# A change to a kernel

A Trainium2 kernel in raw Bass. Each change is traced through the code before it is run; then its result is given, and at the end why.

## The inputs

From the reference program:

~~~python
kernel_name = 'mk_vit_tower_cls_d1_tok_img1024_r4_6bd7bc'
~~~

The reference program's inputs, by name, type and shape:

~~~text
x: float32 [8, 5, 128, 128]
cls_tok: float32 [1, 1, 256]
L0_tok_W: float32 [320, 256]
L0_tok_gamma: float32 [256]
L0_attn_w_qkv: float32 [768, 256]
L0_attn_w_out: float32 [256, 256]
L0_attn_b_out: float32 [256]
L0_ffn_gamma: float32 [256]
L0_ffn_beta: float32 [256]
L0_ffn_router_w: float32 [8, 256]
L0_ffn_W1: float32 [8, 256, 1024]
L0_ffn_W2: float32 [8, 1024, 256]
~~~

## The kernel

This version passes the check below. Parts that the changes do not touch are left out, as marked.

~~~python
from contextlib import ExitStack
import concourse.bass as bass
import numpy as np
from concourse import mybir
F32 = mybir.dt.float32
BF16 = mybir.dt.bfloat16
I32 = mybir.dt.int32
ALU = mybir.AluOpType
ACT = mybir.ActivationFunctionType
AX = mybir.AxisListType
P = 128
B, C, IMG = 8, 5, 128
PATCH = 8
GRID = IMG // PATCH
D = 256
NTOK = GRID * GRID + 1
ROWS = B * NTOK
HEADS, HD = 16, 16
E, F = 8, 1024
KC = D // P
FT = 107
NFEAT = C * PATCH * PATCH
CUT = [0, FT, NFEAT - FT]
TT = NTOK + 1
OC = (TT + 31) // 32 * 32
KT = TT // 3
BANK = 512
TILES = GRID
EPS = 1e-5
TEMP = 1.5
SLOTS = (2 * ROWS + E * (P - 1)) // P
QPART = [0, 0, 1, 1, 0, 2]
KPART = [0, 1, 0, 1, 2, 0]
SPLIT = HD * len(QPART)
MROWS = 3
LEAD = 8
INIT = 7
PRE = 2
LOADS = 2 * len(QPART)
T_VM, T_DUMMY, T_IDHI, T_IDLO, T_VALID, T_INV, T_DESC, T_J128, T_I128, T_I40, T_RESET = (
    0, 1, 2, 19, 36, 53, 70, 78, 95, 223, 263)
T_END = T_RESET + E * 17
def shape_tables():
# ... lines 44 to 49 left out
    sin = (np.sin(ang)[lane % (HD // 2)] * sign[:, None]).astype(np.float32)
    eye = np.eye(P, dtype=np.float32)
    tri = np.triu(np.ones((P, P), np.float32), 1)
    tab = np.zeros((P, T_END), np.float32)
# ... lines 54 to 68 left out
    tab[:, T_RESET:T_END] = np.tile(np.arange(17) != 0, E)
    return cos, sin, eye, tri, tab
class Steps:
    def __init__(self, eng, sem, apart=None):
        self.eng, self.sem, self.n, self.turn, self.apart = eng, sem, 0, 0, apart
    def done(self, ins, apart=None):
        ins.then_inc(self.sem, 1)
        self.n += 1
        wait(self.eng, self.sem, self.turn + self.n, apart or self.apart)
    def enter(self, turn, per):
        self.turn, self.start, self.per = turn * per, self.n, per
    def leave(self, turns):
        assert self.n - self.start == self.per, (self.n, self.start, self.per)
        self.n, self.turn = self.start + self.per * turns, 0
def wait(eng, sem, value, apart=None):
    if not isinstance(value, int) or value > 0:
        eng.wait_ge(sem, value)
        if apart is not None and not isinstance(value, int):
            eng.sem_inc(apart, 1)
def vit_block(nc, x, cls_tok, tok_w, tok_gamma, w_qkv, w_out, b_out, f_gamma, f_beta, router_w, w1, w2,
              cos_in, sin_in, eye_in, tri_in, tab_in, out):
    ctx = ExitStack()
    base = [(nc.sbuf_base + 63) // 64 * 64]
    def at(name, shape, dt, offset):
        return nc.alloc_sbuf_tensor_at(name, shape, dt, offset=offset)
    def size(shape, dt):
        n = 1
        for s in shape[1:]:
            n *= s
        return (n * (2 if dt == BF16 else 4) + 31) // 32 * 32
    class Region:
        def __init__(self, start):
            self.end = start
        def add(self, name, shape, dt=F32):
            t = at(name, shape, dt, self.end)
            self.end += size(shape, dt)
            return t
    with ctx:
        keep = Region(base[0])
        h_tok = keep.add("h_tok", [P, 17, D])
        eye = keep.add("eye", [P, P])
        eyeb = keep.add("eyeb", [P, P], BF16)
        trib = keep.add("trib", [P, P], BF16)
        onesb = keep.add("onesb", [P, P], BF16)
        tab = keep.add("tab", [P, T_END])
        gam_t = keep.add("gam_t", [P, D])
        bout = keep.add("bout", [P, D])
        gam_f = keep.add("gam_f", [P, D])
# ... lines 117 to 151 left out
        tri_f = su.add("tri_f", [P, P])
        wt = su.add("wt", [FT, 3, D])
        xs = su.add("xs", [P, 2, NFEAT])
        xt = su.add("xt", [FT, 2, 3, P])
        zs = su.add("zs", [P, 2, D])
        assert su.end <= ao.end
# ... lines 158 to 190 left out
        W_EXPERT = KC * F * 4
# ... lines 192 to 197 left out
        EARLY = range(first, first + 3)
        OVER_AO = range(first)
        BEHIND = range(first + 3, E)
# ... lines 201 to 218 left out
        mneg = ov.add("mneg", [KT, 2, 3, 4])
        mres = ov.add("mres", [KT, 3, 4])
        mpt = ov.add("mpt", [KT, 2, 3, 3, 4], BF16)
        mtb = ov.add("mtb", [12, 2, TT], BF16)
        assert ov.end <= nc.sbuf_usable_end
        s_ps = ctx.enter_context(nc.psum_tensor("s_ps", [P, 2 * BANK], F32))
        st_ps = [ctx.enter_context(nc.psum_tensor(f"st_ps{i}", [P, 2 * BANK], F32)) for i in range(2)]
        o_ps = ctx.enter_context(nc.psum_tensor("o_ps", [P, BANK], F32))
        m_ps = ctx.enter_context(nc.psum_tensor("m_ps", [P, BANK], F32))
        bank = [s_ps[:, 0:BANK], s_ps[:, BANK:], st_ps[0][:, 0:BANK], st_ps[0][:, BANK:],
                st_ps[1][:, 0:BANK], st_ps[1][:, BANK:], o_ps[:, :], m_ps[:, :]]
        split_rows = nc.dram_tensor("split_rows", [3, 4, P, TT], BF16).ap()
        xn_rows = nc.dram_tensor("xn_rows", [ROWS, D], F32).ap()
        xn_tiles = xn_rows[0:TILES * P].rearrange("(p w) d -> p w d", w=TILES)
        def sem(name):
            return ctx.enter_context(nc.semaphore(name))
        sp_passed, pool_passed, dve_passed = sem("sp_passed"), sem("pool_passed"), sem("dve_passed")
        tok_in = sem("tok_in")
        warm_ready = sem("warm_ready")
        raw_in = sem("raw_in")
        small_in = sem("small_in")
        w_early_in = sem("w_early_in")
        w_late_in = sem("w_late_in")
        pool_step, dve_step, act_step = sem("pool_step"), sem("dve_step"), sem("act_step")
        setup_ready = sem("setup_ready")
        setup_read = sem("setup_read")
        raw_ready = sem("raw_ready")
        init_done = sem("init_done")
        pt_cleared, qs_cleared = sem("pt_cleared"), sem("qs_cleared")
        xs_ready, tok_turned, xt_ready, tok_proj, h_raw = (
            sem("xs_ready"), sem("tok_turned"), sem("xt_ready"), sem("tok_proj"), sem("h_raw"))
        bn1_done, bn2_done, normed, gamma_done = sem("bn1_done"), sem("bn2_done"), sem("normed"), sem("gamma_done")
        stats1, stats2, rstd1, rstd2 = sem("stats1"), sem("stats2"), sem("rstd1"), sem("rstd2")
        z_ready, z_turned, zt_written = sem("z_ready"), sem("z_turned"), sem("zt_written")
        zt_done = sem("zt_done")
        proj_ready, rot_in, x_ready, p1_ready, r_ready, p2_ready, rot_done = (
            sem("proj_ready"), sem("rot_in"), sem("x_ready"), sem("p1_ready"), sem("r_ready"),
# ... lines 256 to 263 left out
        st_ready, exp_done, pv_done, o_read, ob_ready, norm_done = (
            sem("st_ready"), sem("exp_done"), sem("pv_done"), sem("o_read"), sem("ob_ready"), sem("norm_done"))
        bias_added = sem("bias_added")
        oa_ready, op_ready, h1_ready, u_ready, xa_ready, xg_done = (
            sem("oa_ready"), sem("op_ready"), sem("h1_ready"), sem("u_ready"), sem("xa_ready"), sem("xg_done"))
        bn3_done, bn4_done = sem("bn3_done"), sem("bn4_done")
        stats3, stats4, rstd3, rstd4 = sem("stats3"), sem("stats4"), sem("rstd3"), sem("rstd4")
        base_ready, xn_ready, xn_turned, xnt_ready, lg_ready, lg_read = (
            sem("base_ready"), sem("xn_ready"), sem("xn_turned"), sem("xnt_ready"), sem("lg_ready"), sem("lg_read"))
        xn_out, acc_out = [sem("xn_out0"), sem("xn_out1")], sem("acc_out")
        ro_d, ex_ready, mask_ready, rank_ready, oh_ready, wp_ready, wv_ready, list_ready, route_done = (
            sem("ro_d"), sem("ex_ready"), sem("mask_ready"), sem("rank_ready"), sem("oh_ready"),
            sem("wp_ready"), sem("wv_ready"), sem("list_ready"), sem("route_done"))
        xg_in = [sem("xg_in0"), sem("xg_in1")]
        x_turned, xgt_ready, w1_ready, g1_ready, silu_done, g2_ready, y_ready, y_added = (
            sem("x_turned"), sem("xgt_ready"), sem("w1_ready"), sem("g1_ready"), sem("silu_done"),
            sem("g2_ready"), sem("y_ready"), sem("y_added"))
        gid_ready = sem("gid_ready")
        TOK_DMAS = 8 + 3 + 3
        RAW_DMAS = 4
        SMALL_DMAS = 6
        zt_b = zt[:, :, :].rearrange("p k (b t) -> p k b t", t=TT)
        zt_grid = zt_b[:, :, :, 1:NTOK].rearrange("p k b (h w) -> p k b h w", w=GRID)
        at_b = attn_t[:, :, :].rearrange("p g (b t) -> p g b t", t=TT)
        at_grid = at_b[:, :, :, 1:NTOK].rearrange("p g b (h w) -> p g b h w", w=GRID)
        def has_s_kind(kind, j):
            return kind != "first" if j < LEAD else kind != "last"
        def s_of(b, j):
            return (b, j + LEAD) if j < LEAD else (b + 1, j - LEAD)
        def misc_uses(b, kind):
            uses = []
            if kind != "first":
                uses += [(1, "mt", b, 1), (5, "mt", b, 2), (9, "mt", b, 3)]
            if kind == "loop":
                uses += [(0, "p", b + 2, 0), (4, "p", b + 2, 1), (8, "p", b + 2, 2), (12, "p", b + 2, 3)]
            if kind != "last":
                uses += [(13, "mt", b + 1, 0)]
            if kind in ("loop", "short"):
                uses += [(6, "v", b + 1, 0), (10, "v", b + 1, 1), (14, "v", b + 1, 2)]
            return sorted(uses, key=lambda u: u[0])
        def read_of(use):
            _, what, b, n = use
            s, per = {"p": (rot_in, 4), "v": (v_written, 3), "mt": (mt_copied, 4)}[what]
            return s, b * per + n + 1
        def before(b, kind):
            if kind == "first":
                return (0, "v", 0, 2)
            if isinstance(b, int) and b == 0:
                return (13, "mt", 0, 0)
            return (14, "v", b, 2)
        FIRST_BANKS = [[2, 3, 4, 5], [0, 1, 6, 7]]
        PASSES = (B - 4) // 2
# ... lines 316 to 328 left out
        def has_before(b):
            return not isinstance(b, int) or b > 0
        STEP0, STEP_PASSES = 3, 2
        OH_CUTS = ((0, 9), (9, 17), (17, 26), (26, 34))
        def all_steps(eng, body, step=None, per=0):
            for s in range(STEP0):
                body(s, s % 2)
            with eng.Fori(0, STEP_PASSES, 1) as i:
                if step is not None:
                    step.enter(i, 2 * per)
                body(2 * i + STEP0, STEP0 % 2)
                body(2 * i + (STEP0 + 1), (STEP0 + 1) % 2)
                if step is not None:
                    step.leave(STEP_PASSES)
            for s in range(STEP0 + 2 * STEP_PASSES, 12):
                body(s, s % 2)
        def some(w, count=TILES):
            return not isinstance(w, int) or 0 <= w < count
        def rows(w):
            return B if isinstance(w, int) and w == TILES else P
        def pair_end(pair):
            return min(2 * pair + 2, TILES + 1) if isinstance(pair, int) else 2 * pair + 2
        def tile_pairs(eng, t0, t1, body):
            if t0 < 2:
                body(t0, t0 % 2)
                body(t0 + 1, (t0 + 1) % 2)
                t0 += 2
            if t0 < t1:
                with eng.Fori(0, (t1 - t0) // 2, 1) as i:
                    body(2 * i + t0, t0 % 2)
                    body(2 * i + (t0 + 1), (t0 + 1) % 2)
        ot_b = ot[:, :].rearrange("p (c i) -> p c i", i=32)
        oq_b = oq[:, :].rearrange("p (c i) -> p c i", i=32)
        block = ctx.enter_context(nc.Block())
        @block.sync
        def _(sp):
            for b in range(B):
                sp.dma_start(xin[b * GRID:(b + 1) * GRID, :, :, :].rearrange("p (c r) w q -> p c (r w q)", c=C),
                             x[b].rearrange("c (h r) w -> h c (r w)", r=PATCH)).then_inc(tok_in, 16)
            sp.dma_start(wt[:, 0, :], tok_w[0:FT, :]).then_inc(tok_in, 16)
            sp.dma_start(wt[:, 1, :], tok_w[FT:2 * FT, :]).then_inc(tok_in, 16)
            sp.wait_ge(init_done, 1)
            sp.dma_start(wt[1:FT, 2, :], tok_w[2 * FT:NFEAT, :]).then_inc(tok_in, 16)
            w1_v = w1.rearrange("e (k p) f -> p e k f", p=P)
            w2_v = w2.rearrange("e (k p) d -> p e k d", p=P)
            for e in EARLY:
                sp.dma_start(w1_sb[:, e, :, :], w1_v[:, e, :, :]).then_inc(w_early_in, 16)
            def store_split(bb):
                wait(sp, rot_done, 4 * (bb + 1), apart=sp_passed)
                wait(sp, stack_in, 16 * LOADS * bb)
                sp.dma_start(split_rows.rearrange("r c p t -> p r c t"), parts[:, :, :, :]).then_inc(split_out, 16)
            def load_stack(bb, par, cold):
                wait(sp, split_out, 16 * (bb + 1), apart=sp_passed)
                if not cold:
                    wait(sp, st_ready, HEADS * (bb - 1) + 1)
                    wait(sp, s_ready, HEADS * (bb - 1) + 1)
                for dst, c0, pick in ((qs, 0, QPART), (ks, 2, KPART)):
                    src = split_rows[:, c0:c0 + 2, :, :].rearrange("r c (h i) t -> r i (c h) t", i=HD)
                    for r, part in enumerate(pick):
                        sp.dma_start(dst[r * HD:(r + 1) * HD, par, :, :], src[part]).then_inc(stack_in, 16)
            def max_rows(bb, par, g):
                wait(sp, mt_copied, 4 * bb + g + 1)
                for r in range(MROWS):
                    sp.dma_start(qs[SPLIT + r:SPLIT + r + 1, par, 4 * g:4 * g + 4, :],
                                 mtb[4 * r:4 * r + 4, g % 2, :]).then_inc(mrow_in[g], 16)
            def turn(b, par, kind):
                if kind != "first":
                    max_rows(b, par, 1)
                    if kind != "last":
                        load_stack(b + 1, 1 - par, False)
                    max_rows(b, par, 2)
                    max_rows(b, par, 3)
                if kind != "last":
                    max_rows(b + 1, 1 - par, 0)
                if kind == "loop":
                    store_split(b + 2)
            store_split(0)
            load_stack(0, 0, True)
            store_split(1)
            all_turns(sp, turn)
            sp.wait_ge(norm_done, PRE + 4 * B)
            sp.wait_ge(proj_ready, 4 * B)
            W2_AHEAD = 1
            for e in BEHIND:
                sp.dma_start(w1_sb[:, e, :, :], w1_v[:, e, :, :]).then_inc(w_late_in, 16)
            for e in range(E):
                if e >= W2_AHEAD:
                    sp.wait_ge(op_ready, 2 * (e - W2_AHEAD) + 2)
                sp.dma_start(w2_sb[:, e, :, :], w2_v[:, e, :, :]).then_inc(w_late_in, 16)
            sp.wait_ge(oa_ready, TILES + 1)
            for e in OVER_AO:
                sp.dma_start(w1_sb[:, e, :, :], w1_v[:, e, :, :]).then_inc(w_late_in, 16)
            sp.wait_ge(base_ready, TILES + 1)
            for b in range(B):
                sp.dma_start(out[b * NTOK + 1:(b + 1) * NTOK, :].rearrange("(h w) d -> h w d", w=GRID),
                             h_tok[b * GRID:(b + 1) * GRID, 0:TILES, :]).then_inc(acc_out, 16)
            sp.dma_start(out[0:ROWS, :].rearrange("(b n) d -> b n d", n=NTOK)[:, 0, :], h_tok[0:B, TILES, :]).then_inc(acc_out, 16)
            sp.dma_start(out[ROWS:ROWS + P, :], h_tok[:, 0, :]).then_inc(acc_out, 16)
            sp.wait_ge(acc_out, 16 * (B + 2))
            sp.wait_ge(y_added, 16 * SLOTS)
        @block.gpsimd
        def _(pool):
            step = Steps(pool, pool_step, apart=pool_passed)
            pool.memset(wt[:, 2, :], 0.0).then_inc(init_done, 1)
            for n, (ap, value) in enumerate(((mhalf[:, :], -0.5), (onesb[:, :], 1.0), (ks[SPLIT:P, :, :, :], 1.0),
                                             (vv[:, :, :, :, :], 1.0), (lgt[:, :, :], 0.0))):
                pool.wait_ge(init_done, n + 1)
                pool.memset(ap, value).then_inc(init_done, 1)
            def rstd(n, pair, q, ready, shift):
                p, m = (B, 1) if isinstance(pair, int) and pair == TILES // 2 else (P, 2)
                sl = slice(2 * q, 2 * q + m)
                step.done(pool.tensor_scalar(rs[n][0:p, sl], mv[n][0:p, sl, 1], EPS, None, ALU.add))
                last = pool.tensor_tensor(out=rs[n][0:p, sl], in0=rs[n][0:p, sl], in1=mhalf[0:p, 0:m], op=ALU.pow)
                if shift:
                    step.done(last)
                    step.done(pool.tensor_scalar(nb[n][0:p, sl], mv[n][0:p, sl, 0], -1.0, None, ALU.mult))
                    last = pool.tensor_tensor(out=nb[n][0:p, sl], in0=nb[n][0:p, sl], in1=rs[n][0:p, sl], op=ALU.mult)
                last.then_inc(ready, 1)
                wait(pool, ready, pair + 1, apart=pool_passed)
            def tokens_step(s, q):
# ... lines 449 to 453 left out
                for k in range(2):
                    w = 2 * s + k - 2
                    if some(w):
                        wait(pool, normed, w + 1, apart=pool_passed)
                        pool.tensor_tensor(out=h_tok[:, w, :], in0=h_tok[:, w, :], in1=gam_t[:, :],
                                           op=ALU.mult).then_inc(gamma_done, 1)
                        wait(pool, gamma_done, w + 1, apart=pool_passed)
# ... lines 461 to 464 left out
            def turn_rot(bb, c):
                wait(pool, rot_in, 4 * bb + c + 1)
                s = c
                step.done(pool.tensor_tensor(out=rot2[:, s, :], in0=rot2[:, s, :], in1=sin[:, :], op=ALU.mult))
                pool.tensor_tensor(out=rot1[:, s, :], in0=rot1[:, s, :], in1=rot2[:, s, :],
                                   op=ALU.add).then_inc(x_ready, 1)
            def rest1(bb, c):
                wait(pool, p1_ready, 4 * bb + c + 1)
                wait(pool, x_ready, 4 * bb + c + 1)
                s = c
                pool.tensor_tensor(out=rot2[:, s, :], in0=rot1[:, s, :], in1=parts[:, 0, c, :],
                                   op=ALU.subtract).then_inc(r_ready, 1)
            def rest2(bb, c):
                wait(pool, p2_ready, 4 * bb + c + 1)
                s = c
                pool.tensor_tensor(out=parts[:, 2, c, :], in0=rot2[:, s, :], in1=parts[:, 1, c, :],
                                   op=ALU.subtract).then_inc(rot_done, 1)
            def max_parts(bb, g):
                s = g % 2
                wait(pool, s_read, HEADS * bb + 4 * g + 4, apart=pool_passed)
                wait(pool, mt_ready, 4 * bb + g - 1, apart=pool_passed)
                step.done(pool.tensor_scalar(mneg[:, s, :, :], mx[:, s, :, :], -1.0, None, ALU.mult))
                step.done(pool.tensor_copy(mpt[:, s, :, 0, :], mneg[:, s, :, :]))
                step.done(pool.tensor_tensor(out=mres[:, :, :], in0=mneg[:, s, :, :], in1=mpt[:, s, :, 0, :], op=ALU.subtract))
                step.done(pool.tensor_copy(mpt[:, s, :, 1, :], mres[:, :, :]))
                pool.tensor_tensor(out=mpt[:, s, :, 2, :], in0=mres[:, :, :], in1=mpt[:, s, :, 1, :],
                                   op=ALU.subtract).then_inc(mp_ready, 1)
            PER_TURN = 4 + 4 * 4
# ... lines 493 to 510 left out
            pool.tensor_scalar(vv[0:KT, :, 2, :, HD:32], vv[0:KT, :, 2, :, HD:32], tab[0:KT, T_VM:T_VM + 1], None,
                               ALU.mult).then_inc(init_done, 1)
            for bb in range(2):
                for c in range(4):
# ... lines 515 to 517 left out
            def norms_step(s, q):
                for k in range(2):
                    w = 2 * s + k - 2
                    if some(w, TILES + 1):
                        p = rows(w)
                        wait(pool, u_ready, w + 1, apart=pool_passed)
                        pool.tensor_tensor(out=h_tok[0:p, w, :], in0=h_tok[0:p, w, :], in1=ut[0:p, 2 * (1 - q) + k, :],
                                           op=ALU.add).then_inc(base_ready, 1)
                        wait(pool, base_ready, w + 1, apart=pool_passed)
# ... lines 527 to 533 left out
            for k in range(2):
                half = slice(17 * k, 17 * k + 17)
                pool.wait_ge(wp_ready, k + 1)
                for n in range(3):
                    pool.tensor_tensor(out=vals[:, half, 3 + n, :], in0=vals[:, half, 2, :],
                                       in1=wpart[:, n, half].unsqueeze(2).to_broadcast([P, 17, SLOTS]),
                                       op=ALU.mult).then_inc(wv_ready, 1)
            pool.wait_ge(gid_ready, 1)
# ... lines 542 to 544 left out
            def gather(t, par):
                wait(pool, x_turned, t - 1)
                wait(pool, xg_in[par], 8 * (t - par), apart=pool_passed)
                step.done(pool.tensor_copy(g_idx[:, par, :], gid[:, bass.ds(t, 1)]))
                pool.indirect_dma_start(xg[:, par, :], None, xn_rows[:, :],
                                        bass.IndirectOffsetOnAxis(g_idx[:, par, :], 0)).then_inc(xg_in[par], 16)
            def scatter(t, par):
                wait(pool, y_added, 16 * t, apart=pool_passed)
                step.done(pool.tensor_copy(s_idx[:, par, :], sid[:, bass.ds(t, 1)]))
                wait(pool, y_ready, t + 1, apart=pool_passed)
                pool.indirect_dma_start(out[:, :], bass.IndirectOffsetOnAxis(s_idx[:, par, :], 0),
                                        yb[:, par, :], None, compute_op=ALU.add).then_inc(y_added, 16)
            for t in range(4):
                gather(t, t % 2)
            pool.wait_ge(route_done, 1)
            for t in range(2):
                gather(t + 4, t)
                scatter(t, t)
            with pool.Fori(0, (SLOTS - 6) // 2, 1) as i:
                step.enter(i, 4)
                for par in range(2):
                    gather(2 * i + par + 6, par)
                    scatter(2 * i + par + 2, par)
                step.leave((SLOTS - 6) // 2)
            for t in range(SLOTS - 4, SLOTS):
                scatter(t, t % 2)
        @block.scalar
        def _(act):
            act.dma_start(eye[:, :], eye_in).then_inc(tok_in, 16)
            act.dma_start(gam_t[:, :], tok_gamma.unsqueeze(0).to_broadcast([P, D])).then_inc(tok_in, 16)
            act.dma_start(h_tok[0:B, 16, :], cls_tok[0].to_broadcast([B, D])).then_inc(tok_in, 16)
            act.wait_ge(tok_in, 16 * TOK_DMAS)
            act.dma_start(wq_raw[:, :, :], w_qkv.rearrange("(o p) i -> p o i", p=P)).then_inc(raw_in, 16)
            act.dma_start(tab[:, :], tab_in).then_inc(small_in, 16)
            act.dma_start(cos[:, :], cos_in).then_inc(small_in, 16)
            act.dma_start(sin[:, :], sin_in).then_inc(small_in, 16)
            act.dma_start(wo_in[:, :, :], w_out.rearrange("(o p) i -> p o i", p=P)).then_inc(raw_in, 16)
            act.dma_start(r_raw[:, :], router_w).then_inc(raw_in, 16)
            act.dma_start(tri_f[:, :], tri_in).then_inc(raw_in, 16)
            for dst, src in ((bout, b_out), (gam_f, f_gamma), (bet_f, f_beta)):
                act.dma_start(dst[:, :], src.unsqueeze(0).to_broadcast([P, D])).then_inc(small_in, 16)
            def copy_x(w, par):
                wait(act, tok_turned, w - 1)
                act.activation(xs[:, par, :].rearrange("p (r q) -> p r q", q=PATCH), xin[:, :, w, :],
                               ACT.Copy).then_inc(xs_ready, 1)
            def copy_h(w, par):
                wait(act, tok_proj, w + 1)
                act.activation(h_tok[:, w, :], bank[2 + par][:, 0:D], ACT.Copy).then_inc(h_raw, 1)
            def copy_zt(w, par):
                wait(act, z_turned, w + 1)
                if rows(w) == B:
                    src = bank[4 + par][:, 0:KC * B].rearrange("p (k b) -> p k b", k=KC)
                    act.activation(zt_b[:, :, :, 0], src, ACT.Copy).then_inc(zt_written, 1)
                    return
                src = bank[4 + par][:, 0:D].rearrange("p (k b h) -> p k b h", k=KC, b=B)
                for k in range(KC):
                    last = act.activation(zt_grid[:, k, :, :, w], src[:, k, :, :], ACT.Copy)
                last.then_inc(zt_written, 1)
            def make_z(w, k, q):
                p, slot = rows(w), 2 * q + k
                act.activation(zs[0:p, k, :], h_tok[0:p, w, :], ACT.Identity, bias=nb[1][0:p, slot:slot + 1],
                               scale=rs[1][0:p, slot:slot + 1]).then_inc(z_ready, 1)
            def tokens_step(s, q):
# ... lines 608 to 624 left out
            def part1(bb, c):
                wait(act, x_ready, 4 * bb + c + 1)
                if c == 0:
                    wait(act, split_out, 16 * bb)
                act.activation(parts[:, 0, c, :], rot1[:, c, :], ACT.Copy).then_inc(p1_ready, 1)
            def part2(bb, c):
                wait(act, r_ready, 4 * bb + c + 1)
                act.activation(parts[:, 1, c, :], rot2[:, c, :], ACT.Copy).then_inc(p2_ready, 1)
            def copy_z(bb):
                wait(act, v_ready, 3 * bb)
                act.activation(zb[:, :, :], zt_b[:, :, bb, :], ACT.Copy).then_inc(zb_ready, 1)
            def copy_v(bb, par, t):
                wait(act, v_ready, 3 * bb + t + 1)
                wait(act, pv_done, PRE + 4 * (bb - 1))
                dst = vv[0:KT, par, t, :, 0:HD]
                src = m_ps[0:KT, 0:D].rearrange("p (h i) -> p h i", i=HD)
                scale = tab[0:KT, T_VM:T_VM + 1] if t == 2 else 1.0
                act.activation(dst, src, ACT.Copy, scale=scale).then_inc(v_written, 1)
            def copy_mt(bb, g):
                wait(act, mt_ready, 4 * bb + g + 1)
                act.activation(mtb[:, g % 2, :], m_ps[0:12, :].bitcast(BF16)[:, 0:TT], ACT.Copy).then_inc(mt_copied, 1)
            def copy_ob(bb, g):
                wait(act, ob_ready, 4 * bb + g + 1)
                act.activation(at_b[:, g, bb, :], ob[:, 0:TT], ACT.Copy).then_inc(norm_done, 1)
            def turn(b, par, kind):
                mids = kind == "loop"
                for j in range(HEADS):
# ... lines 652 to 674 left out
                    if kind in ("first", "loop") and j == 15:
                        copy_z(b + 2)
            act.wait_ge(init_done, INIT)
            act.wait_ge(zt_done, 1)
            act.wait_ge(pt_cleared, 1)
# ... lines 680 to 691 left out
            def copy_oa(w, slot):
                wait(act, op_ready, w - 3)
                if rows(w) == B:
                    act.activation(oa[:, slot, :, 0:B], at_b[:, :, :, 0], ACT.Copy).then_inc(oa_ready, 1)
                else:
                    for g in range(4):
                        last = act.activation(oa[:, slot, g, :].rearrange("p (b h) -> p b h", b=B),
                                              at_grid[:, g, :, :, w], ACT.Copy)
                    last.then_inc(oa_ready, 1)
            def norm(dst, src, n, slot, p):
                return act.activation(dst, src, ACT.Identity, bias=nb[n][0:p, slot:slot + 1],
                                      scale=rs[n][0:p, slot:slot + 1])
            def norms_step(s, q):
# ... lines 705 to 715 left out
                for k in range(2):
                    w = 2 * s + k - 2
                    if some(w, TILES + 1):
                        p, slot = rows(w), 2 * (1 - q) + k
                        wait(act, rstd3, s)
                        norm(ut[0:p, slot, :], h_tok[0:p, w, :], 0, slot, p).then_inc(u_ready, 1)
                for k in range(2):
                    if some(2 * s + k + 2, TILES + 1):
# ... lines 724 to 733 left out
            def copy_xgt(t, par):
                wait(act, x_turned, t + 1)
                act.activation(xgt[:, par, :, :], bank[4][:, 0:D].rearrange("p (k q) -> p k q", k=KC),
                               ACT.Copy).then_inc(xgt_ready, 1)
            def silu(t, par):
                wait(act, g2_ready, t - 1)
                for half in range(2):
                    wait(act, g1_ready, 2 * t + half + 1)
                    act.activation(ht[:, par, half * 4:half * 4 + 4, :],
                                   bank[2 * par + half].rearrange("p (c q) -> p c q", c=4), ACT.Silu).then_inc(silu_done, 1)
# ... lines 744 to 750 left out
        def _(dve):
# ... lines 752 to 756 left out
            def setup_qkv():
                dve.wait_ge(raw_in, 16 * RAW_DMAS)
                for n in range(3):
                    dve.wait_ge(setup_ready, n + 1)
                    dve.tensor_copy(wqkv_t[:, :, 2 * n * P:(2 * n + 2) * P].rearrange("p k (o q) -> p o k q", o=2),
                                    bank[6 + n % 2].rearrange("p (o k q) -> p o k q", o=2, k=KC)).then_inc(setup_read, 1)
            def setup_out():
                for o in range(KC):
                    dve.tensor_copy(wo_raw[:, o, :, :, 0:HD],
                                    wo_in[:, o, :].rearrange("p (g j i) -> p g j i", g=4, j=4)).then_inc(raw_ready, 1)
                dve.tensor_copy(trib[:, :], tri_f[:, :])
                for n in range(2):
                    dve.wait_ge(setup_ready, n + 4)
                    dve.tensor_copy(wo_t[:, 2 * n:2 * n + 2, :].rearrange("p g d -> p (g d)"),
                                    bank[n]).then_inc(setup_read, 1)
                dve.wait_ge(setup_ready, 6)
                dve.tensor_copy(r_t[:, :, :], bank[0][:, 0:KC * E].rearrange("p (k e) -> p k e", k=KC)).then_inc(setup_read, 1)
            dve.wait_ge(tok_in, 16 * TOK_DMAS)
            dve.tensor_copy(eyeb[:, :], eye[:, :]).then_inc(raw_ready, 1)
            def copy_xt(w, par):
                wait(dve, tok_turned, w + 1)
                wait(dve, tok_proj, w - 1)
                dve.tensor_copy(xt[:, par, :, :], bank[par][0:FT, 0:3 * P].rearrange("p (c q) -> p c q", c=3)).then_inc(xt_ready, 1)
            def moments(n, pair, q, bn_done, ready):
                wait(dve, bn_done, pair_end(pair), apart=dve_passed)
                for k in range(2):
                    if some(2 * pair + k, TILES + 1):
                        p = rows(2 * pair + k)
                        last = dve.bn_aggr(mv[n][0:p, 2 * q + k, :], bst[n][0:p, 2 * q + k, :])
                last.then_inc(ready, 1)
            def tokens_step(s, q):
                if some(2 * s + 1):
                    copy_xt(2 * s + 1, 1)
                for k in range(2):
                    w = 2 * s + k - 4
                    if some(w, TILES + 1):
                        p = rows(w)
                        wait(dve, gamma_done, w + 1 if p == P else TILES, apart=dve_passed)
                        if p == B:
                            wait(dve, rstd2, s - 3)
                        dve.bn_stats(bst[1][0:p, 2 * q + k, :], h_tok[0:p, w, :]).then_inc(bn2_done, 1)
                if some(s - 2, 9):
                    moments(1, s - 2, q, bn2_done, stats2)
                for k in range(2):
                    w, slot = 2 * s + k - 2, 2 * (1 - q) + k
                    if some(w):
                        wait(dve, rstd1, s)
                        dve.tensor_scalar(h_tok[:, w, :], h_tok[:, w, :], mv[0][:, slot, 0:1], rs[0][:, slot:slot + 1],
                                          ALU.subtract, ALU.mult).then_inc(normed, 1)
                for k in range(2):
                    w = 2 * s + k
                    if some(w):
                        wait(dve, h_raw, w + 1, apart=dve_passed)
                        dve.bn_stats(bst[0][:, 2 * q + k, :], h_tok[:, w, :]).then_inc(bn1_done, 1)
                        if k == 0 and some(w + 2):
                            copy_xt(w + 2, 0)
# ... lines 813 to 820 left out
            ROTATE = [2 * i + 1 for i in range(8)] + [2 * i for i in range(8)]
            ROTATE = ROTATE + [HD + i for i in ROTATE]
            def rotate(bb, c):
                wait(dve, proj_ready, 4 * bb + c + 1)
                wait(dve, rot_done, 4 * (bb - 1) + c + 1, apart=dve_passed)
                dve.stream_shuffle(rot2[:, c, :], m_ps[:, 0:TT], ROTATE)
                dve.tensor_tensor(out=rot1[:, c, :], in0=m_ps[:, 0:TT], in1=cos[:, :], op=ALU.mult).then_inc(rot_in, 1)
            def maximum(bb, h):
                wait(dve, s_ready, HEADS * bb + h + 1)
                if h % 4 == 0:
                    wait(dve, mp_ready, 4 * bb + h // 4 - 1)
                ps = st_ps[0] if isinstance(bb, int) and bb == 0 and h < LEAD and h % 2 else s_ps
                dve.tensor_reduce(out=mx[:, (h // 4) % 2, :, h % 4],
                                  in_=ps[0:KT, 0:3 * TT].rearrange("p (q k) -> p q k", q=3),
                                  op=ALU.max, axis=AX.X).then_inc(s_read, 1)
            def normal(bb, g, stage):
# ... lines 837 to 842 left out
                elif stage == 2:
                    step.done(dve.tensor_tensor(out=oq_b[:, :, 0:HD], in0=ot_b[:, :, 0:HD],
                                                in1=rec[:, :].unsqueeze(2).to_broadcast([P, OC // 32, HD]),
                                                op=ALU.mult))
                else:
# ... lines 848 to 900 left out
            def norms_step(s, q):
                for k in range(2):
# ... lines 903 to 916 left out
                    if some(w, TILES + 1):
                        p = rows(w)
                        wait(dve, h1_ready, w + 1, apart=dve_passed)
                        dve.bn_stats(bst[0][0:p, 2 * q + k, :], h_tok[0:p, w, :]).then_inc(bn3_done, 1)
                    w, slot = 2 * s + k - 4, 2 * q + k
                    if some(w, TILES + 1):
# ... lines 923 to 946 left out
            def b17(ap):
                return ap.unsqueeze(2).to_broadcast([P, 17, E])
# ... lines 949 to 977 left out
            step.done(dve.tensor_tensor(out=tot[:, :, :], in0=cum[:, :, :], in1=tot[:, :, :], op=ALU.subtract))
            step.done(dve.tensor_tensor(out=big17[:, :, :], in0=cum[:, :, 16:17].to_broadcast([P, E, 17]),
                                        in1=tab[:, T_J128:T_J128 + 17].unsqueeze(1).to_broadcast([P, E, 17]), op=ALU.is_gt))
            step.done(dve.tensor_reduce(out=ntl[:, 0, :], in_=big17[:, :, :], op=ALU.add, axis=AX.X))
            step.done(dve.tensor_tensor_scan(ntl[:, 1, :], tab[:, T_VALID:T_VALID + E], ntl[:, 0, :], 0.0, ALU.mult, ALU.add))
# ... lines 983 to 986 left out
            step.done(dve.tensor_tensor(out=posn[:, :, :], in0=posn[:, :, :],
                                        in1=ntl[:, 2:3, :].to_broadcast([P, 17, E]), op=ALU.add))
            for k in range(2):
                step.done(dve.tensor_tensor(out=tmp8[:, :, :], in0=posn[:, :, :], in1=sel[k][:, :, :], op=ALU.mult))
# ... lines 991 to 997 left out
            def b17n(ap, n):
                return ap.unsqueeze(2).to_broadcast([P, 17, n])
            dve.wait_ge(xn_out[0], 16 * 10)
            dve.wait_ge(xn_out[1], 16 * 9)
            halves = [slice(17 * k, 17 * k + 17) for k in range(2)]
            for half in halves:
                dve.tensor_tensor(out=vals[:, half, 2, :], in0=b17n(poaf[:, half], SLOTS),
                                  in1=tab[:, T_I40:T_I40 + SLOTS].unsqueeze(1).to_broadcast([P, 17, SLOTS]),
                                  op=ALU.is_equal).then_inc(wp_ready, 1)
            for k, half in enumerate(halves):
# ... lines 1008 to 1010 left out
                for c0, c1 in OH_CUTS[2 * k:2 * k + 2]:
                    dve.tensor_tensor(out=ohp[:, c0:c1, :], in0=popf[:, c0:c1].unsqueeze(2).to_broadcast([P, c1 - c0, P]),
                                      in1=tab[:, T_I128:T_I128 + P].unsqueeze(1).to_broadcast([P, c1 - c0, P]),
                                      op=ALU.is_equal).then_inc(oh_ready, 1)
            step.done(dve.tensor_tensor(out=ecmp[:, :, :], in0=ntl[0:1, 1:2, :].to_broadcast([1, SLOTS, E]),
                                        in1=tab[0:1, T_I40:T_I40 + SLOTS].unsqueeze(2).to_broadcast([1, SLOTS, E]), op=ALU.is_le))
            step.done(dve.tensor_reduce(out=esum[:, :], in_=ecmp[:, :, :], op=ALU.add, axis=AX.X))
            step.done(dve.tensor_scalar(eid[:, :], esum[:, :], float(E - 1), None, ALU.min))
# ... lines 1019 to 1035 left out
            def copy_w1(t, par):
                wait(dve, g1_ready, 2 * t - 2)
                e = dve.value_load(eid[0:1, bass.ds(t, 1)], min_val=0, max_val=E - 1)
                for k in range(KC):
                    dve.tensor_copy(w1c[:, par, k, :], w1_sb[:, e, k, :]).then_inc(w1_ready, 1)
            def scale_y(t, par):
                wait(dve, g2_ready, t + 1)
                wait(dve, y_added, 16 * (t - 1))
                dve.tensor_scalar(yb[:, par, :], bank[5 + par][:, 0:D], lwt[:, bass.ds(t, 1)], None, ALU.mult).then_inc(y_ready, 1)
# ... lines 1045 to 1053 left out
        def _(pe):
            def mm(out_, lhs, rhs, start, stop):
                return pe.matmul(out_, lhs, rhs, start=start, stop=stop)
            def setup_qkv():
                pe.wait_ge(raw_in, 16 * RAW_DMAS)
                for n in range(3):
                    wait(pe, setup_read, n - 1)
                    for a in range(2):
                        for k in range(KC):
                            c0 = (2 * a + k) * P
                            last = pe.transpose(bank[6 + n % 2][:, c0:c0 + P], wq_raw[:, 2 * n + a, k * P:(k + 1) * P], eye[:, :])
                    last.then_inc(setup_ready, 1)
            def setup_out():
                pe.wait_ge(raw_ready, 3)
                for n in range(2):
                    for a in range(2):
                        for o in range(KC):
                            c0 = (2 * a + o) * P
                            last = pe.transpose(bank[n][:, c0:c0 + P],
                                                wo_raw[:, o, 2 * n + a, :, :].rearrange("p j i -> p (j i)"), eye[:, :])
                    last.then_inc(setup_ready, 1)
                pe.wait_ge(setup_read, 4)
                for k in range(KC):
                    last = pe.transpose(bank[0][:, k * E:(k + 1) * E], r_raw[:, k * P:(k + 1) * P], eye[0:E, 0:E])
                last.then_inc(setup_ready, 1)
                pe.wait_ge(setup_read, 6)
            def warm_up():
                pe.wait_ge(warm_ready, 2)
                for turn_ in range(3):
                    for half in range(2):
                        for g in range(4):
                            lo = 32 * g
                            pe.matmul(bank[g][:, half * D:half * D + D], zt[lo:lo + 32, 0, half * P:half * P + P],
                                      zt[lo:lo + 32, 0, 0:D], start=True, stop=True)
                for half in range(2):
                    for g in range(4):
                        lo = 32 * g
                        pe.matmul(bank[4 + g // 2][lo:lo + 32, 0:D], zt[:, 0, lo:lo + 32], zt[:, 0, 0:D],
                                  start=True, stop=True)
                for n in range(6):
                    mm(bank[6][:, 0:D], warm_r[:, n % 2, 0:P], warm_r[:, 0, 0:D], True, True)
                for n in range(6):
                    mm(bank[7][:, 0:P], warm_r[:, n % 2, 0:P], warm_r[:, 0, 0:P], True, True)
                for n in range(4):
                    mm(bank[6][:, 0:BANK], warm_r[:, n % 2, 0:P], warm_r[:, 0, 0:BANK], True, True)
            def turn_x(w, par):
                wait(pe, xs_ready, w + 1)
                wait(pe, xt_ready, w - 1)
                for c in range(3):
                    last = pe.transpose(bank[par][0:FT, c * P:(c + 1) * P], xs[:, par, CUT[c]:CUT[c] + FT], eye[:, :])
                last.then_inc(tok_turned, 1)
            def project(w, par):
                wait(pe, xt_ready, w + 1)
                wait(pe, h_raw, w - 1)
                for c in range(3):
                    last = mm(bank[2 + par][:, 0:D], xt[:, par, c, :], wt[:, c, :], c == 0, c == 2)
                last.then_inc(tok_proj, 1)
            def turn_z(w, par, p=P):
                wait(pe, z_ready, w + 1)
                for k in range(KC):
                    last = pe.transpose(bank[4 + par][:, k * p:(k + 1) * p], zs[0:p, par, k * P:(k + 1) * P], eye[0:p, 0:p])
                last.then_inc(z_turned, 1)
            def tokens_step(s, q):
                for k in range(2):
                    w = 2 * s + k
                    if some(w + 1):
                        turn_x(w + 1, 1 - k)
                    if some(w):
                        project(w, k)
                    if some(w - 6, TILES + 1):
                        turn_z(w - 6, k, rows(w - 6))
                if isinstance(s, int) and s == 8:
                    setup_qkv()
            warm_up()
            pe.wait_ge(tok_in, 16 * TOK_DMAS)
            turn_x(0, 0)
            all_steps(pe, tokens_step)
            def wide(ps, lhs, rhs):
                for t in range(3):
                    l = lhs(t)
                    if t == 1:
                        a = BANK - TT
                        mm(ps[0:KT, TT:BANK], l, rhs[:, 0:a], True, True)
                        mm(ps[0:KT, BANK:2 * TT], l, rhs[:, a:TT], True, True)
                    else:
                        last = mm(ps[0:KT, t * TT:(t + 1) * TT], l, rhs, True, True)
                return last
            def scores(bb, par, h):
                if h == 0:
                    wait(pe, stack_in, 16 * LOADS * (bb + 1))
                ahead = isinstance(bb, int) and bb == 0 and h < LEAD
                wait(pe, s_read, HEADS * bb + h - ahead)
                wide(st_ps[0] if ahead and h % 2 else s_ps, lambda t: qs[0:SPLIT, par, h, t * KT:(t + 1) * KT], ks[0:SPLIT, par, h, :]).then_inc(s_ready, 1)
            def scores_t(bb, par, h):
                if h % 4 == 0:
                    wait(pe, mrow_in[h // 4], 16 * MROWS * (bb + 1))
                wait(pe, exp_done, PRE + HEADS * bb + h - 1)
                wide(st_ps[h % 2], lambda t: ks[:, par, h, t * KT:(t + 1) * KT], qs[:, par, h, :]).then_inc(st_ready, 1)
            def weigh(bb, par, g, t):
                if t == 0:
                    wait(pe, exp_done, PRE + HEADS * bb + 4 * g + 4)
                    if g == 0:
                        wait(pe, v_written, 3 * (bb + 1))
                    wait(pe, o_read, PRE + 4 * bb + g)
                for j in range(4):
                    h = 4 * g + j
                    last = mm(o_ps[32 * j:32 * j + 32, 0:TT], vv[:, par, t, h, :],
                              pt[:, h % 8, t * TT:(t + 1) * TT], t == 0, t == 2)
                if t == 2:
                    last.then_inc(pv_done, 1)
# ... lines 1164 to 1214 left out
            setup_out()
            pe.wait_ge(init_done, INIT)
            pe.wait_ge(qs_cleared, 2)
            pe.sem_inc(pv_done, PRE)
# ... lines 1219 to 1221 left out
            def out_project(w, k, slot, p):
                wait(pe, oa_ready, w + 1)
                wait(pe, h1_ready, w - 1)
                for g2 in range(4):
                    last = mm(bank[k][0:p, 0:D], oa[:, slot, g2, 0:p], wo_t[:, g2, :], g2 == 0, g2 == 3)
                last.then_inc(op_ready, 1)
            def turn_xn(w, par, slot, p):
                wait(pe, xn_ready, w + 1)
                for k in range(KC):
                    last = pe.transpose(bank[2 + par][:, k * p:(k + 1) * p], xn[0:p, slot, k * P:(k + 1) * P], eye[0:p, 0:p])
                last.then_inc(xn_turned, 1)
            def logits(w, par, p=P):
                wait(pe, xnt_ready, w + 1)
                wait(pe, lg_read, PRE + w - 1)
                for k in range(KC):
                    last = mm(bank[4 + par][0:p, 0:E], xnt[:, par, k, 0:p], r_t[:, k, :], k == 0, k == KC - 1)
                last.then_inc(lg_ready, 1)
            def norms_step(s, q):
                for k in range(2):
                    w = 2 * s + k
                    if some(w - 6, TILES + 1):
                        turn_xn(w - 6, k, 2 * (1 - q) + k, rows(w - 6))
                    if some(w, TILES + 1):
                        out_project(w, k, 2 * q + k, rows(w))
                for k in range(2):
                    if some(2 * s + k - 6, TILES + 1):
                        logits(2 * s + k - 6, k, rows(2 * s + k - 6))
# ... lines 1249 to 1262 left out
            def turn_g(t, par):
                wait(pe, xg_in[par], 8 * (t - par) + 16)
                wait(pe, xgt_ready, t)
                for k in range(KC):
                    last = pe.transpose(bank[4][:, k * P:(k + 1) * P], xg[:, par, k * P:(k + 1) * P], eye[:, :])
                last.then_inc(x_turned, 1)
            def gemm1(t, par):
                wait(pe, xgt_ready, t + 1)
                wait(pe, w1_ready, KC * (t + 1))
                for half in range(2):
                    wait(pe, silu_done, 2 * t - 3 + half)
                    for c in range(4):
                        for k in range(KC):
                            f0 = (half * 4 + c) * P
                            last = mm(bank[2 * par + half][:, c * P:(c + 1) * P], w1c[:, par, k, f0:f0 + P],
                                      xgt[:, par, k, :], k == 0, k == KC - 1)
                    last.then_inc(g1_ready, 1)
            def gemm2(t, par, e):
                wait(pe, y_ready, t - 1)
                for c in range(F // P):
                    if c % 4 == 0:
                        wait(pe, silu_done, 2 * t + c // 4 + 1)
                    last = mm(bank[5 + par][:, 0:D], ht[:, par, c, :], w2_sb[:, e, c, :], c == 0, c == F // P - 1)
                last.then_inc(g2_ready, 1)
            def expert(t):
                return pe.value_load(eid[0:1, bass.ds(t, 1)], min_val=0, max_val=E - 1)
# ... lines 1289 to 1294 left out
            def tile(t, par, more):
                e_before = expert(t - 1)
                gemm1(t, par)
                if more:
                    turn_g(t + 1, 1 - par)
                gemm2(t - 1, 1 - par, e_before)
# ... lines 1301 to 1303 left out
def kernel(x, cls_tok, L0_tok_W, L0_tok_gamma, L0_attn_w_qkv, L0_attn_w_out, L0_attn_b_out, L0_ffn_gamma,
# ... lines 1305 to 1313 left out
    args = {k: nc.dram_tensor(k, v.shape, mybir.dt.from_np(v.dtype), kind="ExternalInput").ap() for k, v in data.items()}
    args["out"] = nc.dram_tensor("out", (ROWS + P, D), F32, kind="ExternalOutput").ap()
# ... lines 1316 to 1319 left out
~~~

## The check

Each version is built for the chip and then run in the instruction-level simulator with its race detector on. The run must end, and the outputs must be finite and agree with the reference within bounds. A version can fail by a data race, a semaphore race, a deadlock, NaN or inf, wrong values, a read of memory that it has not written, or a refusal by the build. The simulator fills memory that was never written with NaN and refuses most reads of bytes that still belong to an earlier tile.

## Change 1, to the kernel above

~~~diff
--- before.py
+++ after.py
@@ -1079,6 +1079,7 @@
                 pe.wait_ge(setup_read, 6)
             def warm_up():
                 pe.wait_ge(warm_ready, 2)
+                pe.wait_ge(tok_in, 16 * (TOK_DMAS - 1))
                 for turn_ in range(3):
                     for half in range(2):
                         for g in range(4):
~~~

### Trace

1. The diff has one hunk, in the PE function `warm_up`. After `pe.wait_ge(warm_ready, 2)` it adds `pe.wait_ge(tok_in, 16 * (TOK_DMAS - 1))`. It touches one semaphore, `tok_in`. No buffer, bank, shape or index changes, and nothing is removed.

2. The value: `TOK_DMAS = 8 + 3 + 3` is 14, so the new wait is for 16 × 13 = 208. The full count is 16 × 14 = 224.

3. The increments of `tok_in`, as printed:
 - SP: eight loads of `xin` (`for b in range(B)`), then `wt[:, 0, :]` and `wt[:, 1, :]`, then, after `sp.wait_ge(init_done, 1)`, `wt[1:FT, 2, :]`. That makes 11.
 - ACT: `eye`, `gam_t` and `h_tok[0:B, 16, :]`. That makes 3.
 
 Together they are 14 DMAs of 16 each, which agrees with `TOK_DMAS`.

4. Can 208 be unreachable, so that PE hangs? SP issues its first ten loads without any printed wait. Its eleventh needs `init_done` at 1, which is Pool's first printed memset, `pool.memset(wt[:, 2, :], 0.0).then_inc(init_done, 1)`. ACT issues its three before its first wait. None of these waits for PE, so the count reaches 224 and the new wait ends. `warm_ready`'s producers are in left-out lines, but the wait on it is unchanged. No deadlock follows from the new line.

5. Does the added wait change data order? The warm-up matmuls read `zt` and `warm_r` and write banks 0 to 7. They read nothing that the `tok_in` DMAs load. The next PE line after `warm_up()` is `pe.wait_ge(tok_in, 16 * TOK_DMAS)`, ahead of `turn_x(0, 0)`, which reads `eye`. Every real consumer of token data therefore still stands behind the full count. Delaying the warm-up moves its writes no later than the point where PE already waited for 224, in PE program order. No stale data and no wrong value come of it.

6. Which increments meet 208? Question: is there a single set of 13 DMAs whose completion the wait names? For there to be, one DMA must be known to complete last, or must be issued only after 208 is reached.
 - SP's eleventh DMA is issued after `init_done` reaches 1, which depends on Pool alone. No wait on `tok_in` precedes it on SP.
 - ACT's three DMAs are issued at the start. ACT's `act.wait_ge(tok_in, 16 * TOK_DMAS)` comes after all three.
 
 So all 14 can be in flight together, issued from two engines.

7. Does queue order pick out the last one? The Trainium skill's DMA page states that completion is not FIFO per issuing engine, and that with DMAs in flight sharing one semaphore, a later DMA's early engine increments can fill the count an earlier one was meant to supply. So 208 may be met with `wt[1:FT, 2, :]` outstanding, or `gam_t`, or `xin` of batch 7, or with several DMAs each missing a few increments. Different sets of increments can satisfy the same wait.

8. Could a neighbour close that? The other printed `tok_in` waits, on ACT, DVE (`dve.wait_ge(tok_in, 16 * TOK_DMAS)`) and PE, all ask for 224, where all 14 DMAs must have ended and there is no choice. The new one is the only printed wait at an intermediate value of this semaphore. Nothing orders the fourteenth DMA's increment after PE passes 208, because no issuer of a `tok_in` DMA waits for PE first. The suspicion stays open.

9. Comparison with intermediate waits elsewhere: Pool's `pool.wait_ge(init_done, n + 1)` follows one engine's own increments, each waited for before the next. `wait(pool, xg_in[par], 8 * (t - par), apart=pool_passed)` holds a gather until the preceding gather of its parity has arrived. `acc_out` is waited for at its full 16 × (B + 2). Those have a determined set of increments behind each value. The new wait has none.

10. Weighing: legality and space are untouched, the wait terminates, and no data depends on it. What remains is that 208 on `tok_in` is reachable by different subsets of 14 unordered DMA increments, whatever the schedule. The race detector should report this as a semaphore race even though the warm-up's numbers would be harmless. The residual doubt is whether the detector objects to a partial wait that guards no data. Forecast: the version fails with a semaphore race at the new line.

Verdict before the run: it fails with a semaphore race (chance of passing: 9 in 100).

### Result

The version failed with a semaphore race.

~~~text
SemaphoreRace: PE (I-4907) waits for semaphore $103 tok_in >= 208, which can be met by SP (I-152) (incremented it to 16), Activation (I-1789) (incremented it to 32), SP (I-153) (incremented it to 48), Activation (I-1790) (incremented it to 64), SP (I-154) (incremented it to 80), Activation (I-1791) (incremented it to 96), SP (I-155) (incremented it to 112), SP (I-156) (incremented it to 128), SP (I-157) (incremented it to 144), SP (I-158) (incremented it to 160), SP (I-159) (incremented it to 176), SP (I-160) (incremented it to 192), SP (I-161) (incremented it to 208) and also by Activation (I-1789) (incremented it to 32), SP (I-153) (incremented it to 48), Activation (I-1790) (incremented it to 64), SP (I-154) (incremented it to 80), Activation (I-1791) (incremented it to 96), SP (I-155) (incremented it to 112), SP (I-156) (incremented it to 128), SP (I-157) (incremented it to 144), SP 
~~~

## Trying a fix

Steps 6 and 7 found it. The message's first set is SP (I-152) to (I-161) plus Activation (I-1789) to (I-1791), 13 of 14; its second, cut short, lacks I-152. Only 224, the full 16 * TOK_DMAS, names one set. The other printed tok_in waits already use it.

~~~diff
--- before.py
+++ after.py
@@ -1080,5 +1080,5 @@
             def warm_up():
                 pe.wait_ge(warm_ready, 2)
-                pe.wait_ge(tok_in, 16 * (TOK_DMAS - 1))
+                pe.wait_ge(tok_in, 16 * TOK_DMAS)
                 for turn_ in range(3):
                     for half in range(2):
~~~

The warm-up stays held behind the token loads, and 224 needs all 14 DMAs, so only one set meets it. No issuer of those DMAs has a printed wait on PE, hence no deadlock. The later wait for 224 becomes redundant and harmless. Warm-up writes still precede turn_x in PE order. A small doubt remains about left-out lines around warm_ready, but the unchanged later wait already relied on the same count. Chance of passing: 96 in 100.

The patched version passed the check.

The run confirms that the full count clears the race; the patched version was not run on a chip. It is a cure, since 224 leaves no choice of DMAs. It gives up the warm-up's overlap with the fourteenth load and makes PE's next `tok_in` wait redundant. The forecast's "No issuer of those DMAs has a printed wait on PE" is false: SP waits for `st_ready` and ACT for `tok_turned`, but only after issuing these loads.

## Why change 1 failed

Among equal DMA increments, as here, one that a wait does not count must be ordered after the wait or after the counted ones. At 208 the increments left over are ordered after neither, so the message can name two sets. Before the change, every printed `tok_in` wait took the full count, so none was left over. Only the checker objects here: the warm-up matmuls read `zt` and `warm_r`, which no printed `tok_in` DMA names as its destination, and the kernel passed with no `tok_in` wait ahead of them (not run on a chip).

The trace in hindsight. The forecast was right. Steps 6 and 7 decided it: all 14 DMAs can be in flight together, and queue order does not single out the last. The result settles the doubt in step 10, whether the detector objects to a partial wait that guards no data: it does. The patched version passed with only the value raised to the full count, which bears the two steps out. Step 4 left the producers of `warm_ready` unchecked, since they are in left-out lines, but the verdict did not rest on them.

To carry over. When a wait is added on a semaphore shared by several DMAs in flight, compare its value with the full count; at anything less, ask whether one fixed set of DMAs must supply it, even if the wait guards no data.
